# A change to a kernel

A Trainium2 kernel in Tile for eight cores. Each change is traced through the code before it is run; then its result is given, and at the end why.

## The inputs

From the reference program:

~~~python
kernel_name = 'mk_conv_seq_d2_conv_nchw256_258f44'
~~~

The reference program's inputs, by name, type and shape, before any split over the cores:

~~~text
x: bfloat16 [4, 256, 64, 64]
L0_conv_theta_w: bfloat16 [128, 256]
L0_conv_theta_b: bfloat16 [128]
L0_conv_phi_w: bfloat16 [128, 256]
L0_conv_phi_b: bfloat16 [128]
L0_conv_g_w: bfloat16 [128, 256]
L0_conv_g_b: bfloat16 [128]
L0_conv_w_w: bfloat16 [256, 128]
L0_conv_w_b: bfloat16 [256]
L0_conv_gamma: bfloat16 [256]
L0_conv_beta: bfloat16 [256]
L1_conv_theta_w: bfloat16 [32, 256]
L1_conv_theta_b: bfloat16 [32]
L1_conv_phi_w: bfloat16 [32, 256]
L1_conv_phi_b: bfloat16 [32]
L1_conv_g_w: bfloat16 [128, 256]
L1_conv_g_b: bfloat16 [128]
L1_conv_out_w: bfloat16 [256, 128]
L1_conv_out_b: bfloat16 [256]
L1_conv_gamma: bfloat16 [1]
~~~

## The kernel

This version passes the check below. Lines that stand in the diff are not repeated here, as marked.

~~~python
from concourse import mybir
import concourse.bass as bass
from concourse.libnrt import logical_to_physical_core_id, PhysicalAddress, get_dma_mask_from_physical
AF = mybir.ActivationFunctionType
ALU = mybir.AluOpType
AX = mybir.AxisListType
BF = mybir.dt.bfloat16
F32 = mybir.dt.float32
NCH = 8
CW = 256
# ... lines 11 to 17 stand in the diff
    r = arm.logical % 8
    base = arm.logical - r
    node = base + dst_rank
    dst = PhysicalAddress.from_phys(logical_to_physical_core_id(node % 128, node // 128, trn_type="TRN2"))
    mask = get_dma_mask_from_physical(arm.pa.phys, dst.phys)
# ... lines 23 to 37 stand in the diff
    for q in range(4):
        SP.dma_start(out=xx[:, :, q * 512:(q + 1) * 512], in_=xin[:, :, q * 512:(q + 1) * 512])
    wnat = T([128, 3, 256], BF, "wnat")
    for i, nm in enumerate(["phi", "theta", "g"]):
        SP.dma_start(out=wnat[:, i, :], in_=ins[f"L0_conv_{nm}_w"][:, :])
    wonat = T([128, 2, 128], BF, "wonat")
    SP.dma_start(out=wonat[:], in_=ins["L0_conv_w_w"].rearrange("(h p) i -> p h i", p=128))
    g1nat = T([128, 256], BF, "g1nat")
    SP.dma_start(out=g1nat[:], in_=ins["L1_conv_g_w"][:, :])
    ownat = T([128, 2, 128], BF, "ownat")
    SP.dma_start(out=ownat[:], in_=ins["L1_conv_out_w"].rearrange("(h p) i -> p h i", p=128))
    pid = SP.partition_id()
    A.preload_act_table_set("natural_log_exp_and_others")
    rowb = T([1, 2, 128], BF, "rowb")
    A.dma_start(out=rowb[:, 0, :], in_=ins["L0_conv_phi_b"].rearrange("(o c) -> o c", o=1))
    A.dma_start(out=rowb[:, 1, :], in_=ins["L0_conv_g_b"].rearrange("(o c) -> o c", o=1))
    ident = T([128, 128], BF, "ident")
    idf = T([128, 128], BF, "idf")
    V.memset(idf[:], 0.0)
    G_.affine_select(out=ident[:], in_=idf[:], compare_op=ALU.not_equal, fill=1.0, base=0,
                     pattern=[[-1, 128]], channel_multiplier=1)
    epsc = T([128, 1], F32, "epsc")
    V.memset(epsc[:], 1e-5)
    shf = T([128, 1], F32, "shf")
# ... lines 62 to 69 stand in the diff
    tb1 = T([128, 1], BF, "tb1")
    G_.memset(tb1[:], 0.0)
    for i, nm in enumerate(["theta", "phi"]):
        for e in range(2):
            G_.dma_start(out=w1nat[64 * e:64 * e + 32, i, :], in_=ins[f"L1_conv_{nm}_w"][:, :])
    G_.dma_start(out=colb[:, 0:1], in_=ins["L0_conv_theta_b"].rearrange("(c o) -> c o", o=1))
    G_.dma_start(out=colb[:, 1:3], in_=ins["L0_conv_gamma"].rearrange("(h c) -> c h", h=2), allow_slow_non_contiguous=True)
    G_.dma_start(out=colb[:, 8:9], in_=ins["L1_conv_gamma"].rearrange("(o c) -> o c", o=1).broadcast_to([128, 1]))
    G_.dma_start(out=colb[:, 3:5], in_=ins["L0_conv_beta"].rearrange("(h c) -> c h", h=2), allow_slow_non_contiguous=True)
    G_.dma_start(out=colb[:, 5:6], in_=ins["L1_conv_g_b"].rearrange("(c o) -> c o", o=1))
    G_.dma_start(out=colb[:, 6:8], in_=ins["L1_conv_out_b"].rearrange("(h c) -> c h", h=2), allow_slow_non_contiguous=True)
    G_.dma_start(out=tb1[0:32, :], in_=ins["L1_conv_theta_b"].rearrange("(c o) -> c o", o=1))
    G_.dma_start(out=tb1[64:96, :], in_=ins["L1_conv_theta_b"].rearrange("(c o) -> c o", o=1))
    colf = T([128, 9], F32, "colf")
    tb1f = T([128, 1], F32, "tb1f")
    gT = T([128, 4, 132], BF, "gT")
    NM = T([128, 2, 97], BF, "NM")
    gamf = colf[:, 8:9]
    kt_rx = T([128, 128], BF, "kt_rx")
# ... lines 89 to 97 stand in the diff
                cc.remote_dma(dst_ap, src_ap, remote_sem=cc.sems[sem], pid=dst.pnc, routing_id=dst.rid,
                              dma_engine_mask=mask)
                cc.wait_inc(cc.sems[sem], bin(mask).count("1"), acquire=[dst_ap])
        def ctile(shape, dt=F32):
            return P("C", shape, dt)
        def dtile(shape, dt=F32):
# ... lines 104 to 136 stand in the diff
        gram(1)
        xpose(3)
        for k in range(2):
            wp = ctile([128, 3, 128], BF)
            for i in range(3):
                PE.transpose(wp[:, i, :], wnat[:, i, k * 128:(k + 1) * 128], ident[:])
            A.activation(out=WT[:, k, :], in_=wp[:].rearrange("p a b -> p (a b)"), func=AF.Copy)
        gram(2)
        wp = dtile([128, 2, 128], BF)
        for h in range(2):
            PE.transpose(wp[:, h, :], wonat[:, h, :], ident[:])
# ... lines 148 to 155 stand in the diff
        U = T([128, 2, 256], BF, "U")
        Up = dtile([128, 2, 128])
        for m in range(2):
            for k in range(2):
                PE.matmul(Up[:, m, :], lhsT=G[:, k, m * 128:(m + 1) * 128], rhs=WT[:, k, 0:128], start=(k == 0), stop=(k == 1))
        vpn = T([1, 128], BF, "vpn")
        vrow = T([1, 384], BF, "vrow")
        V.scalar_tensor_tensor(vpn[:], rowb[:, 0, :], HALF, vps[:, 0:128], ALU.mult, ALU.add)
        V.tensor_copy(vrow[:, 256:384], vps[:, 256:384])
        A.activation(out=U[:, :, 0:128], in_=Up[:], func=AF.Copy)
        ktp = ctile([128, 128])
        PE.matmul(ktp[:], lhsT=rowb[:, 1, :], rhs=vpn[:], start=True, stop=False)
        PE.matmul(ktp[:], lhsT=vrow[:, 256:384], rhs=rowb[:, 0, :], start=False, stop=False)
        for k in range(2):
            PE.matmul(ktp[:], lhsT=WT[:, k, 256:384], rhs=U[:, k, 0:128], start=False, stop=(k == 1))
        KT = T([128, 128], BF, "KT")
        V.tensor_scalar(KT[:], ktp[:], 1.0 / FULL, None, ALU.mult)
        G_.tensor_copy(colf[:], colb[:])
        G_.tensor_copy(tb1f[:], tb1[:])
        G_.memset(gT[:, :, 128:132], 1.0)
        pair_send(kt_rx[:], KT[:], 0)
        Ut = dtile([128, 2, 128])
        for m in range(2):
            for k in range(2):
                PE.matmul(Ut[:, m, :], lhsT=G[:, k, m * 128:(m + 1) * 128], rhs=WT[:, k, 128:256], start=(k == 0), stop=(k == 1))
        A.activation(out=U[:, :, 128:256], in_=Ut[:], func=AF.Copy)
        vtn = T([1, 128], BF, "vtn")
        V.tensor_scalar(vtn[:], vps[:, 128:256], -1.0 / HALF, None, ALU.mult)
        V.tensor_copy(vrow[:, 128:256], vps[:, 128:256])
        mps = ctile([128, 1])
        for k in range(2):
            PE.matmul(mps[:], lhsT=WT[:, k, 128:256], rhs=G[:, k, 256:257], start=(k == 0), stop=(k == 1))
        muc = T([128, 1], BF, "muc")
        V.scalar_tensor_tensor(muc[:], mps[:], 1.0 / HALF, colf[:, 0:1], ALU.mult, ALU.add)
        Pps = dtile([128, 256])
        PE.matmul(Pps[:], lhsT=KT[:], rhs=WoT[:], start=True, stop=False)
# ... lines 192 to 204 stand in the diff
        for k in range(2):
            PE.matmul(ttp[:], lhsT=WT[:, k, 128:256], rhs=U[:, k, 128:256], start=(k == 0), stop=False)
        PE.matmul(ttp[:], lhsT=vrow[:, 128:256], rhs=vtn[:], start=False, stop=True)
        Tc = T([128, 128], BF, "Tc")
        V.tensor_scalar(Tc[:], ttp[:], 1.0 / (8.0 * HALF), None, ALU.mult)
        PE.matmul(Pps[:], lhsT=kt_rx[:], rhs=WoT[:], start=False, stop=True)
        Pb = T([128, 256], BF, "Pb")
        V.tensor_copy(Pb[:], Pps[:])
        PTps = dtile([128, 2, 128])
        for h in range(2):
            PE.matmul(PTps[:, h, :], lhsT=WoT[:, h * 128:(h + 1) * 128], rhs=KT[:], start=True, stop=False)
            PE.matmul(PTps[:, h, :], lhsT=WoT[:, h * 128:(h + 1) * 128], rhs=kt_rx[:], start=False, stop=True)
        PT = T([128, 2, 128], BF, "PT")
        A.activation(out=PT[:], in_=PTps[:], func=AF.Copy)
        theta0(1)
        mub = ctile([128, 4])
        for h in range(2):
            PE.matmul(mub[:, h:h + 1], lhsT=Pb[:, h * 128:(h + 1) * 128], rhs=muc[:], start=True, stop=True)
            PE.matmul(mub[:, 2 + h:3 + h], lhsT=Pb[:, h * 128:(h + 1) * 128], rhs=colb[:, 0:1], start=True, stop=True)
        tpp = dtile([128, 2, 128])
        for h in range(2):
            PE.matmul(tpp[:, h, :], lhsT=Pb[:, h * 128:(h + 1) * 128], rhs=Tc[:], start=True, stop=True)
        stat = T([128, 4], F32, "stat")
        mub_s = T([128, 2], F32, "mub_s")
# ... lines 229 to 235 stand in the diff
            V.scalar_tensor_tensor(scr[:], tpp[:, h, :], 1.0, PT[:, h, :], ALU.mult, ALU.mult, accum_out=qc[:, h:h + 1])
# ... lines 237 to 262 stand in the diff
        V.scalar_tensor_tensor(nms[:], bs[:, 2:4], -1.0, bs[:, 2:4], ALU.mult, ALU.mult)
        var = T([128, 2], F32, "var")
        for h in range(2):
            V.tensor_scalar(var[:, h:h + 1], bs[:, h:h + 1], nms[:, h:h + 1], 0.0, ALU.add, ALU.max)
        lnv = T([128, 2], F32, "lnv")
# ... lines 268 to 281 stand in the diff
        Qps = dtile([128, 320])
        for h in range(2):
            PE.matmul(Qps[:], lhsT=PTs[:, h, :], rhs=W1T[:, h, :], start=(h == 0), stop=(h == 1))
        Q = T([128, 320], BF, "Q")
        V.tensor_copy(Q[:, 96:192], Qps[:, 96:192])
# ... lines 287 to 296 stand in the diff
            w = ctile([128, 224]) if m == 0 else dtile([128, 224])
            PE.matmul(w[:, 0:128], lhsT=wnat[:, 1, m * 128:(m + 1) * 128], rhs=Q[:, 192:320], start=True, stop=False)
            PE.matmul(w[:, 0:128], lhsT=ident[:], rhs=W1T[:, m, 192:320], start=False, stop=True)
# ... lines 300 to 390 stand in the diff
        att = [T([128, 2, 128], BF, f"att{i}") for i in range(2)]
        attT = [T([128, CW], BF, f"attT{i}") for i in range(2)]
        ot = [T([128, 2, CW], BF, f"ot{i}") for i in range(NCH)]
        keys = [pho, phr]
        vals = [gT, g_rx]
        def logits(c, hf, rows=32):
            s = stile([128, 2, 2, CW])
            for u in range(2):
                for e in range(2):
                    rg = 64 * e
                    jt = 2 * u + e
                    PE.matmul(s[:, e, u, :], lhsT=keys[hf][rg:rg + rows, jt * 128:(jt + 1) * 128],
                              rhs=tha[rg:rg + rows, c * CW:(c + 1) * CW], start=True, stop=True)
            return s
        def expo(c, hf, s, bias):
            kw = {"bias": bias} if bias is not None else {}
# ... lines 407 to 447 stand in the diff
            with tc.If(pid == 0):
                for c in range(NCH):
                    for r in range(8):
# ... lines 451 to 477 stand in the diff
                G_.memset(t[96:97, :], 1.0)
            for c in range(NCH):
                for t in range(2):
                    s = stile([128, 2, 512])
                    for hf in range(2):
                        PE.matmul(s[:, hf, :], lhsT=tha[0:32, c * CW + t * 128:c * CW + (t + 1) * 128], rhs=keys[hf][0:32, :], start=True, stop=True)
                    V.tensor_reduce(mx[:, t:t + 1], s[:].rearrange("p f j -> p (f j)"), axis=AX.X, op=ALU.max)
                for e in range(2):
                    V.tensor_scalar(NM[:, :, 32 + 64 * e:33 + 64 * e], mx[:, 0:2].unsqueeze(2), -1.0, None, ALU.mult)
                np_ = dtile([128, 2, 128], BF)
                for t in range(2):
                    PE.transpose(np_[0:97, t, :], NM[:, t, :], ident[:])
                npv = np_[:].rearrange("p t c -> p (t c)")
                for rr in (32, 96):
                    V.tensor_copy(tha[rr:rr + 1, c * CW:(c + 1) * CW], npv[rr:rr + 1, :])
# ... lines 493 to 500 stand in the diff
~~~

## The check

Each version is built for the chip and then run in the instruction-level simulator with its race detector on. The run must end, and the outputs must be finite and agree with the reference within bounds. A version can fail by a data race, a semaphore race, a deadlock, NaN or inf, wrong values, a read of memory that it has not written, or a refusal by the build. The simulator fills memory that was never written with NaN and refuses most reads of bytes that still belong to an earlier tile. Tile gives a tile its slot at its first write; tiles of one tag take their slots in the order in which the code first writes them, while other ready work may be reordered; a deadlock over slots is found when the kernel is built.

## Change 1, to the kernel above

~~~diff
--- before.py
+++ after.py
@@ -11,7 +11,6 @@
 HALF = 2048.0
 FULL = 4096.0
 SHIFT = 45.0
-BOUND = 120.0
 def input_shard_spec():
     return {"x": (("core_a", "core_b"), None, "hbm", None)}
 def _route(arm, dst_rank):
@@ -23,15 +22,20 @@
     return dst, mask
 def kernel(tc, ins, outs):
     nc = tc.nc
-    with tc.sbuf_pool(name="sb", bufs=1) as pool, tc.psum_pool(name="ps", bufs=2) as pp:
+    with tc.sbuf_pool(name="sb", bufs=1) as pool, tc.psum_pool(name="ps", bufs=1) as pp:
         with tc.manual_schedule():
             _body(tc, nc, ins, outs, pool, pp)
 def _body(tc, nc, ins, outs, pool, pp):
     out = outs[0]
     def T(shape, dt, name):
         return pool.tile(shape, dt, name=name)
+    turn = {}
     def P(tag, shape, dt=F32):
-        return pp.tile(shape, dt, tag=tag, name="ps_" + tag)
+        base, n, step = {"E": (0, 4, 1), "S": (0, 2, 2), "C": (4, 2, 1), "D": (6, 2, 1), "X": (0, 2, 1), "Y": (2, 2, 1)}[tag]
+        i = turn.get(tag, 0)
+        turn[tag] = i + 1
+        off = (base + (i % n) * step) * 2048
+        return pp.tile(shape, dt, offset=off, bufs=1, name="ps_" + tag)
     V, A, G_, PE, SP = nc.vector, nc.scalar, nc.gpsimd, nc.tensor, nc.sync
     xx = T([128, 2, 2048], BF, "xx")
     xin = ins["x"][0].rearrange("(k p) a b -> p k (a b)", p=128)
@@ -62,8 +66,8 @@
     V.memset(shf[:], -SHIFT)
     XT = T([128, 16, 257], BF, "XT")
     V.memset(XT[:, :, 256:257], 1.0)
-    one32 = T([32, 1], BF, "one32")
-    V.memset(one32[:], 1.0)
+    ones = T([128, 1], F32, "ones")
+    V.memset(ones[:], 1.0)
     w1nat = T([96, 2, 256], BF, "w1nat")
     G_.memset(w1nat[:], 0.0)
     colb = T([128, 9], BF, "colb")
@@ -89,9 +93,10 @@
     st_rx = T([128, 8, 4], F32, "st_rx")
     phi_rx = T([96, 512], BF, "phi_rx")
     g_rx = T([128, 4, 132], BF, "g_rx")
+    ok_rx = T([128, 8, 1], F32, "ok_rx")
     orx = [T([128, 8, 2, CW], BF, f"orx{k}") for k in range(NCH)]
-    shared = [kt_rx, st_rx, phi_rx, g_rx] + orx
-    with tc.collective(replica_groups=[list(range(8))], shared_outs=[s[:] for s in shared], sems=4 + 2 * NCH) as cc:
+    shared = [kt_rx, st_rx, phi_rx, g_rx, ok_rx] + orx
+    with tc.collective(replica_groups=[list(range(8))], shared_outs=[s[:] for s in shared], sems=6 + 2 * NCH) as cc:
         def pair_send(dst_ap, src_ap, sem):
             for arm in tc.SwitchCoreId([mybir.EngineType.Pool], n=256):
                 dst, mask = _route(arm, (arm.logical % 8) ^ 1)
@@ -104,33 +109,33 @@
             return P("D", shape, dt)
         def stile(shape, dt=F32):
             return P("S", shape, dt)
+        def etile(shape, dt=F32):
+            return P("E", shape, dt)
         wu = dtile([128, 128], BF)
-        for _ in range(20):
+        for _ in range(22):
             PE.transpose(wu[:], ident[:], ident[:])
         WT = T([128, 2, 384], BF, "WT")
         WoT = T([128, 256], BF, "WoT")
         outT = T([128, 256], BF, "outT")
         W1T = T([128, 2, 320], BF, "W1T")
-        tps = {}
+        GG = []
         def xpose(q):
-            if q % 2 == 0:
-                tps[q // 2] = stile([128, 2, 4, 256], BF)
-            tp = tps[q // 2][:, q % 2]
+            tp = P("X", [128, 4, 256], BF)
             for i in range(4):
                 for k in range(2):
                     nt = q * 4 + i
                     PE.transpose(tp[:, i, k * 128:(k + 1) * 128], xx[:, k, nt * 128:(nt + 1) * 128], ident[:])
-                if i == 1:
-                    V.tensor_copy(XT[:, q * 4:q * 4 + 2, 0:256], tp[:, 0:2, :])
-            A.activation(out=XT[:, q * 4 + 2:q * 4 + 3, 0:256], in_=tp[:, 2:3, :], func=AF.Copy)
-            V.tensor_copy(XT[:, q * 4 + 3:q * 4 + 4, 0:256], tp[:, 3:4, :])
+            V.tensor_copy(XT[:, q * 4:q * 4 + 3, 0:256], tp[:, 0:3, :])
+            A.activation(out=XT[:, q * 4 + 3:q * 4 + 4, 0:256], in_=tp[:, 3:4, :], func=AF.Copy)
         def gram(q):
+            if q == 0:
+                GG.append(P("Y", [128, 512]))
+                GG.append(P("Y", [128, 512]))
             for i in range(4):
                 nt = q * 4 + i
-                PE.matmul(GG[:, 0, 0:257], lhsT=XT[:, nt, 0:128], rhs=XT[:, nt, :], start=(nt == 0), stop=(nt == 15))
-                PE.matmul(GG[:, 1, 0:257], lhsT=XT[:, nt, 128:256], rhs=XT[:, nt, :], start=(nt == 0), stop=(nt == 15))
+                for k in range(2):
+                    PE.matmul(GG[k][:, 0:257], lhsT=XT[:, nt, k * 128:(k + 1) * 128], rhs=XT[:, nt, :], start=(nt == 0), stop=(nt == 15))
         xpose(0)
-        GG = stile([128, 2, 512])
         xpose(1)
         gram(0)
         xpose(2)
@@ -148,8 +153,8 @@
         A.activation(out=WoT[:], in_=wp[:].rearrange("p a b -> p (a b)"), func=AF.Copy)
         gram(3)
         G = T([128, 2, 257], BF, "G")
-        V.tensor_copy(G[:, 0, :], GG[:, 0, 0:257])
-        A.activation(out=G[:, 1, :], in_=GG[:, 1, 0:257], func=AF.Copy)
+        V.tensor_copy(G[:, 0, :], GG[0][:, 0:257])
+        A.activation(out=G[:, 1, :], in_=GG[1][:, 0:257], func=AF.Copy)
         vps = ctile([1, 384])
         for k in range(2):
             PE.matmul(vps[:], lhsT=G[:, k, 256:257], rhs=WT[:, k, :], start=(k == 0), stop=(k == 1))
@@ -192,13 +197,11 @@
         th0 = T([128, 2048], BF, "th0")
         thps = {}
         def theta0(q):
-            if q % 2 == 0:
-                thps[q // 2] = stile([128, 2, 512])
-            tp = thps[q // 2][:, q % 2, :]
+            tp = thps[q] = etile([128, 512])
             for k in range(2):
-                PE.matmul(tp, lhsT=WT[:, k, 128:256], rhs=xx[:, k, q * 512:(q + 1) * 512], start=(k == 0), stop=(k == 1))
+                PE.matmul(tp[:], lhsT=WT[:, k, 128:256], rhs=xx[:, k, q * 512:(q + 1) * 512], start=(k == 0), stop=(k == 1))
         def theta0_evac(q):
-            A.activation(out=th0[:, q * 512:(q + 1) * 512], in_=thps[q // 2][:, q % 2, :], func=AF.Copy)
+            A.activation(out=th0[:, q * 512:(q + 1) * 512], in_=thps[q][:], func=AF.Copy)
         theta0(0)
         theta0_evac(0)
         ttp = ctile([128, 128])
@@ -229,7 +232,6 @@
         ptbs = T([128, 2], F32, "ptbs")
         A.activation(out=mub_s[:], in_=mub[:, 0:2], func=AF.Square, scale=0.3535533905932738)
         A.activation(out=stat[:, 2:4], in_=mub[:, 0:2], func=AF.Copy, scale=0.125)
-        A.activation(out=ptbs[:], in_=mub[:, 2:4], func=AF.Copy)
         scr = T([128, 128], BF, "scr")
         qc = T([128, 2], F32, "qc")
         for h in range(2):
@@ -237,26 +239,27 @@
         V.tensor_tensor(stat[:, 0:2], qc[:], mub_s[:], ALU.add)
         inc = cc.remote_dma_broadcast_einops(st_rx[:], stat[:], remote_sem=cc.sems[1], repeat="R p f -> S p R f")
         cc.wait_inc(cc.sems[1], inc, acquire=[st_rx[:]])
+        theta0(2)
+        theta0_evac(1)
         for k in range(2):
             wp = ctile([128, 320], BF)
             for i in range(2):
                 PE.transpose(wp[:, i * 96:(i + 1) * 96], w1nat[:, i, k * 128:(k + 1) * 128], ident[0:96, 0:96])
             PE.transpose(wp[:, 192:320], g1nat[:, k * 128:(k + 1) * 128], ident[:])
             V.tensor_copy(W1T[:, k, :], wp[:])
-        theta0(2)
-        theta0_evac(1)
+        theta0_evac(2)
         theta0(3)
-        theta0_evac(2)
+        theta0_evac(3)
+        wp = dtile([128, 2, 128], BF)
+        for h in range(2):
+            PE.transpose(wp[:, h, :], ownat[:, h, :], ident[:])
         phps = []
-        for q in range(4):
-            if q % 2 == 0:
-                pt2 = stile([128, 2, 512])
-            t = pt2[0:96, q % 2, :]
-            phps.append(t)
+        def phi_first(q):
+            phps.append(etile([128, 512]))
             for k in range(2):
-                PE.matmul(t, lhsT=W1T[:, k, 96:192], rhs=xx[:, k, q * 512:(q + 1) * 512], start=(k == 0), stop=False)
-            if q == 0:
-                theta0_evac(3)
+                PE.matmul(phps[q][0:96, :], lhsT=W1T[:, k, 96:192], rhs=xx[:, k, q * 512:(q + 1) * 512], start=(k == 0), stop=False)
+        for q in range(3):
+            phi_first(q)
         bs = T([128, 4], F32, "bs")
         V.tensor_reduce(bs[:], st_rx[:].rearrange("p r f -> p f r"), axis=AX.X, op=ALU.add)
         nms = T([128, 2], F32, "nms")
@@ -268,14 +271,16 @@
         rstd = T([128, 2], F32, "rstd")
         A.activation(out=lnv[:], in_=var[:], func=AF.Ln, bias=epsc[:])
         A.activation(out=rstd[:], in_=lnv[:], func=AF.Exp, scale=-0.5)
+        A.activation(out=outT[:], in_=wp[:].rearrange("p a b -> p (a b)"), func=AF.Copy, scale=gamf)
+        A.activation(out=ptbs[:], in_=mub[:, 2:4], func=AF.Copy)
         PTs = T([128, 2, 128], BF, "PTs")
         for h in range(2):
             V.tensor_scalar(PTs[:, h, :], PT[:, h, :], rstd[:, h:h + 1], colf[:, 1 + h:2 + h], ALU.mult, ALU.mult)
         dco = T([128, 2], F32, "dco")
         scl = T([128, 2], F32, "scl")
         dcb = T([128, 2], BF, "dcb")
+        G_.tensor_tensor(scl[:], rstd[:], colf[:, 1:3], ALU.mult)
         G_.tensor_tensor(dco[:], ptbs[:], bs[:, 2:4], ALU.subtract)
-        G_.tensor_tensor(scl[:], rstd[:], colf[:, 1:3], ALU.mult)
         G_.tensor_tensor(dco[:], dco[:], scl[:], ALU.mult)
         G_.tensor_tensor(dco[:], dco[:], colf[:, 3:5], ALU.add)
         G_.tensor_copy(dcb[:], dco[:])
@@ -287,10 +292,31 @@
         A.activation(out=Q[:, 192:320], in_=Qps[:, 192:320], func=AF.Copy)
         A.activation(out=Q[:, 0:96], in_=Qps[:, 0:96], func=AF.Copy)
         phi = T([96, 512], BF, "phi")
-        for q in range(4):
-            PE.matmul(phps[q], lhsT=Q[:, 96:192], rhs=th0[:, q * 512:(q + 1) * 512], start=False, stop=True)
-            V.tensor_reduce(phi[:, q * 128:(q + 1) * 128].rearrange("p (y x) -> p y x", y=4),
-                            phps[q].rearrange("p (y dy x dx) -> p y x dy dx", y=4, dy=2, dx=2), axis=AX.XY, op=ALU.max)
+        pev = [T([128, 512], BF, f"pev{i}") for i in range(3)]
+        pmx = [T([128, 256], BF, f"pmx{i}") for i in range(3)]
+        def pool_psum(dst, src):
+            V.tensor_reduce(dst.rearrange("p (y x) -> p y x", y=4),
+                            src.rearrange("p (y dy x dx) -> p y x dy dx", y=4, dy=2, dx=2), axis=AX.XY, op=ALU.max)
+        def pool_sbuf(dst, i, np_):
+            v = pev[i][0:np_].rearrange("p (y dy r) -> p y dy r", y=4, dy=2)
+            V.tensor_tensor(pmx[i][0:np_].rearrange("p (y r) -> p y r", y=4), v[:, :, 0, :], v[:, :, 1, :], ALU.max)
+            w = pmx[i][0:np_].rearrange("p (r dx) -> p r dx", dx=2)
+            V.tensor_tensor(dst, w[:, :, 0], w[:, :, 1], ALU.max)
+        def phi_second(q):
+            PE.matmul(phps[q][0:96, :], lhsT=Q[:, 96:192], rhs=th0[:, q * 512:(q + 1) * 512], start=False, stop=True)
+        csum = T([96, 1], F32, "csum")
+        negc = T([96, 1], F32, "negc")
+        phi_second(0)
+        phi_second(1)
+        phi_first(3)
+        phi_second(3)
+        phi_second(2)
+        A.activation(out=pev[0][0:96, :], in_=phps[3][0:96, :], func=AF.Copy)
+        pool_psum(phi[:, 0:128], phps[0][0:96, :])
+        pool_psum(phi[:, 128:256], phps[1][0:96, :])
+        V.tensor_reduce(csum[:], phi[:, 0:128], axis=AX.X, op=ALU.add)
+        pool_sbuf(phi[:, 384:512], 0, 96)
+        pool_psum(phi[:, 256:384], phps[2][0:96, :])
         pair_send(phi_rx[:], phi[:], 2)
         Wc = T([128, 2, 224], BF, "Wc")
         for m in range(2):
@@ -300,91 +326,63 @@
             PE.matmul(w[:, 128:224], lhsT=wnat[:, 1, m * 128:(m + 1) * 128], rhs=Q[:, 0:96], start=True, stop=False)
             PE.matmul(w[:, 128:224], lhsT=ident[:], rhs=W1T[:, m, 0:96], start=False, stop=True)
             A.activation(out=Wc[:, m, :], in_=w[:], func=AF.Copy)
-        cps = ctile([128, 2])
-        for k in range(2):
-            PE.matmul(cps[0:96, 0:1], lhsT=W1T[:, k, 0:96], rhs=dcb[:, k:k + 1], start=(k == 0), stop=(k == 1))
-        for k in range(2):
-            PE.matmul(cps[:, 1:2], lhsT=W1T[:, k, 192:320], rhs=dcb[:, k:k + 1], start=(k == 0), stop=(k == 1))
-        thb = T([96, 1], F32, "thb")
-        A.activation(out=thb[:], in_=cps[0:96, 0:1], func=AF.Identity, bias=tb1f[0:96, :])
-        gbc = T([128, 1], BF, "gbc")
-        A.activation(out=gbc[:], in_=cps[:, 1:2], func=AF.Identity, bias=colf[:, 5:6])
+        A.activation(out=negc[:], in_=csum[:], func=AF.Copy, scale=-1.0 / 128.0)
         gpl = T([128, 512], BF, "gpl")
         tha = T([97, 2048], BF, "tha")
-        thsq = T([32, 2048], BF, "thsq")
-        phsq = T([32, 1024], BF, "phsq")
         pho = T([97, 512], BF, "pho")
         phr = T([97, 512], BF, "phr")
-        csum = T([96, 1], F32, "csum")
-        negc = T([96, 1], F32, "negc")
-        phs = T([96, 512], BF, "phs")
         gps = {}
         def theta(q):
-            tp = ctile([128, 512]) if q % 2 == 0 else dtile([128, 512])
+            tp = ctile([128, 512])
             for k in range(2):
                 PE.matmul(tp[0:96, :], lhsT=Wc[:, k, 128:224], rhs=xx[:, k, q * 512:(q + 1) * 512], start=(k == 0), stop=(k == 1))
             A.activation(out=tha[0:96, q * 512:(q + 1) * 512], in_=tp[0:96, :], func=AF.Identity, bias=thb[:])
-            G_.tensor_tensor(thsq[:, q * 512:(q + 1) * 512], tha[0:32, q * 512:(q + 1) * 512], tha[0:32, q * 512:(q + 1) * 512], ALU.mult)
         def gmm(q):
-            if q % 2 == 0:
-                gps[q // 2] = stile([128, 2, 512])
-            gp = gps[q // 2][:, q % 2, :]
+            gps[q] = etile([128, 512])
             for k in range(2):
-                PE.matmul(gp, lhsT=Wc[:, k, 0:128], rhs=xx[:, k, q * 512:(q + 1) * 512], start=(k == 0), stop=(k == 1))
-            V.tensor_reduce(gpl[:, q * 128:(q + 1) * 128].rearrange("p (y x) -> p y x", y=4),
-                            gp.rearrange("p (y dy x dx) -> p y x dy dx", y=4, dy=2, dx=2), axis=AX.XY, op=ALU.max)
+                PE.matmul(gps[q][:], lhsT=Wc[:, k, 0:128], rhs=xx[:, k, q * 512:(q + 1) * 512], start=(k == 0), stop=(k == 1))
+        gmm(0)
+        gmm(1)
+        cps = dtile([128, 2])
+        for k in range(2):
+            PE.matmul(cps[0:96, 0:1], lhsT=W1T[:, k, 0:96], rhs=dcb[:, k:k + 1], start=(k == 0), stop=(k == 1))
+        for k in range(2):
+            PE.matmul(cps[:, 1:2], lhsT=W1T[:, k, 192:320], rhs=dcb[:, k:k + 1], start=(k == 0), stop=(k == 1))
+        thb = T([96, 1], F32, "thb")
+        gbc = T([128, 1], BF, "gbc")
+        A.activation(out=thb[:], in_=cps[0:96, 0:1], func=AF.Identity, bias=tb1f[0:96, :])
+        A.activation(out=pev[1][:], in_=gps[0][:], func=AF.Copy)
+        V.tensor_scalar(pho[0:96, :], phi[:], negc[:], None, ALU.add)
+        pool_psum(gpl[:, 128:256], gps[1][:])
         theta(0)
-        theta(1)
-        gmm(0)
-        A.activation(out=phs[:], in_=phi[:], func=AF.Copy, accum_out=csum[:])
-        A.activation(out=negc[:], in_=csum[:], func=AF.Copy, scale=-1.0 / 512.0)
-        gmm(1)
-        V.tensor_scalar(pho[0:96, :], phi[:], negc[:], None, ALU.add)
-        theta(2)
-        A.activation(out=phsq[:, 0:512], in_=phi[0:32, :], func=AF.Square, bias=negc[0:32, :])
-        V.tensor_scalar(phr[0:96, :], phi_rx[:], negc[:], None, ALU.add)
-        A.activation(out=phsq[:, 512:1024], in_=phi_rx[0:32, :], func=AF.Square, bias=negc[0:32, :])
         gmm(2)
         gmm(3)
-        theta(3)
-        nps = ctile([128, 24])
-        for i in range(8):
-            PE.matmul(nps[:, 16 + i:17 + i], lhsT=phsq[:, i * 128:(i + 1) * 128], rhs=one32[:], start=True, stop=True)
-        for i in range(16):
-            PE.matmul(nps[:, i:i + 1], lhsT=thsq[:, i * 128:(i + 1) * 128], rhs=one32[:], start=True, stop=True)
-        nmx = T([128, 2], BF, "nmx")
+        A.activation(out=pev[2][:], in_=gps[2][:], func=AF.Copy)
+        pool_sbuf(gpl[:, 0:128], 1, 128)
+        pool_psum(gpl[:, 384:512], gps[3][:])
+        pool_sbuf(gpl[:, 256:384], 2, 128)
+        V.tensor_scalar(phr[0:96, :], phi_rx[:], negc[:], None, ALU.add)
+        pst = dtile([128, 256], BF)
+        for h in range(2):
+            PE.transpose(pst[:, h * 128:(h + 1) * 128], PTs[:, h, :], ident[:])
+        A.activation(out=gbc[:], in_=cps[:, 1:2], func=AF.Identity, bias=colf[:, 5:6])
+        Psc = T([128, 256], BF, "Psc")
+        A.activation(out=Psc[:], in_=pst[:], func=AF.Copy)
         gtp = dtile([128, 4, 128], BF)
-        for q in range(4):
+        for q in (1, 0, 3, 2):
             PE.transpose(gtp[:, q, :], gpl[:, q * 128:(q + 1) * 128], ident[:])
         V.tensor_copy(gT[:, :, 0:128], gtp[:])
         pair_send(g_rx[:], gT[:], 3)
-        V.tensor_reduce(nmx[:, 1:2], nps[:, 16:24], axis=AX.X, op=ALU.max)
-        V.tensor_reduce(nmx[:, 0:1], nps[:, 0:16], axis=AX.X, op=ALU.max)
-        rps = ctile([1, 2, 128])
-        for i in range(2):
-            PE.matmul(rps[:, i, :], lhsT=nmx[:, i:i + 1], rhs=ident[:], start=True, stop=True)
-        rmx = T([1, 2], F32, "rmx")
-        V.tensor_reduce(rmx[:], rps[:], axis=AX.X, op=ALU.max)
-        flag = T([1, 1], mybir.dt.int32, "flag")
-        V.tensor_scalar(flag[:], rmx[:, 0:1], rmx[:, 1:2], BOUND * BOUND, ALU.mult, ALU.is_lt)
-        fps = ctile([128, 2])
-        wp = dtile([128, 2, 128], BF)
-        for h in range(2):
-            PE.transpose(wp[:, h, :], ownat[:, h, :], ident[:])
-        A.activation(out=outT[:], in_=wp[:].rearrange("p a b -> p (a b)"), func=AF.Copy, scale=gamf)
-        pst = dtile([128, 256], BF)
-        for h in range(2):
-            PE.transpose(pst[:, h * 128:(h + 1) * 128], PTs[:, h, :], ident[:])
-        Psc = T([128, 256], BF, "Psc")
-        A.activation(out=Psc[:], in_=pst[:], func=AF.Copy)
-        for h in range(2):
-            PE.matmul(fps[:, h:h + 1], lhsT=outT[:, h * 128:(h + 1) * 128], rhs=gbc[:], start=True, stop=True)
+        fps = dtile([128, 2])
         fpss = T([128, 2], F32, "fpss")
-        A.activation(out=fpss[:], in_=fps[:], func=AF.Copy)
         fin = T([128, 2], F32, "fin")
-        G_.tensor_scalar(fin[:], colf[:, 6:8], gamf, None, ALU.mult)
-        G_.tensor_tensor(fin[:], fin[:], fpss[:], ALU.add)
-        G_.tensor_tensor(fin[:], fin[:], dco[:], ALU.add)
+        def final_bias():
+            for h in range(2):
+                PE.matmul(fps[:, h:h + 1], lhsT=outT[:, h * 128:(h + 1) * 128], rhs=gbc[:], start=True, stop=True)
+            V.tensor_copy(fpss[:], fps[:])
+            G_.tensor_scalar(fin[:], colf[:, 6:8], gamf, None, ALU.mult)
+            G_.tensor_tensor(fin[:], fin[:], fpss[:], ALU.add)
+            G_.tensor_tensor(fin[:], fin[:], dco[:], ALU.add)
         mx = T([128, 4], F32, "mx")
         rl = T([128, NCH, 2], F32, "rl")
         PTl = [T([128, 2, 4, CW], BF, f"PTl{i}") for i in range(2)]
@@ -407,41 +405,44 @@
             A.activation(out=PTl[c % 2][:, hf], in_=s[:].rearrange("p e u i -> p (e u) i"), func=AF.Exp, **kw)
         apss = {}
         def pv(c):
-            apss[c] = ctile([128, 2, 132])
             for t in range(2):
+                ap_ = apss[c, t] = ctile([128, 132])
                 n = 0
                 for hf in range(2):
                     for sl in range(4):
                         jt = 2 * (sl % 2) + sl // 2
-                        PE.matmul(apss[c][:, t, 0:129], lhsT=PTl[c % 2][:, hf, sl, t * 128:(t + 1) * 128],
+                        PE.matmul(ap_[:, 0:129], lhsT=PTl[c % 2][:, hf, sl, t * 128:(t + 1) * 128],
                                   rhs=vals[hf][:, jt, 0:129], start=(n == 0), stop=(n == 7))
                         n += 1
-        def norm(c):
-            V.reciprocal(rl[:, c, :], apss[c][:, :, 128])
-            for t in range(2):
-                V.tensor_scalar(att[c % 2][:, t, :], apss[c][:, t, 0:128], rl[:, c, t:t + 1], None, ALU.mult)
+                V.reciprocal(rl[:, c, t:t + 1], ap_[:, 128:129])
+                V.tensor_scalar(att[c % 2][:, t, :], ap_[:, 0:128], rl[:, c, t:t + 1], None, ALU.mult)
         ops = {}
+        def out_first(c):
+            ops[c] = dtile([128, 2, CW])
         def tpose(c):
             tp = dtile([128, 2, 128], BF)
             for t in range(2):
                 PE.transpose(tp[:, t, :], att[c % 2][:, t, :], ident[:])
             V.tensor_copy(attT[c % 2][:], tp[:].rearrange("p t c -> p (t c)"))
-        def outp(c):
-            op = dtile([128, 2, CW])
+        def out_mm(c, h, last):
+            if not last:
+                PE.matmul(ops[c][:, h, :], lhsT=Psc[:, h * 128:(h + 1) * 128], rhs=th0[:, c * CW:(c + 1) * CW], start=True, stop=False)
+            else:
+                PE.matmul(ops[c][:, h, :], lhsT=outT[:, h * 128:(h + 1) * 128], rhs=attT[c % 2][:], start=False, stop=True)
+        def out_evac(c):
             for h in range(2):
-                PE.matmul(op[:, h, :], lhsT=Psc[:, h * 128:(h + 1) * 128], rhs=th0[:, c * CW:(c + 1) * CW], start=True, stop=False)
-                PE.matmul(op[:, h, :], lhsT=outT[:, h * 128:(h + 1) * 128], rhs=attT[c % 2][:], start=False, stop=True)
-            for h in range(2):
-                V.scalar_tensor_tensor(ot[c][:, h, :], op[:, h, :], fin[:, h:h + 1], xx[:, h, c * CW:(c + 1) * CW], ALU.add, ALU.add)
-        def send(c):
+                V.scalar_tensor_tensor(ot[c][:, h, :], ops[c][:, h, :], fin[:, h:h + 1], xx[:, h, c * CW:(c + 1) * CW], ALU.add, ALU.add)
+        def send(c, slow=False):
             for arm in tc.SwitchCoreId([mybir.EngineType.Pool], n=256):
                 r = arm.logical % 8
                 if r == 0:
-                    cc.wait_inc(cc.sems[4 + c], 3 * 16, acquire=[orx[c][:, 1:4]])
-                    cc.wait_inc(cc.sems[4 + NCH + c], 4 * 8, acquire=[orx[c][:, 4:8]])
+                    if not slow:
+                        cc.wait_inc(cc.sems[4 + c], 3 * 16, acquire=[orx[c][:, 1:4]])
+                        cc.wait_inc(cc.sems[4 + NCH + c], 4 * 8, acquire=[orx[c][:, 4:8]])
                     continue
                 dst, mask = _route(arm, 0)
-                cc.remote_dma(orx[c][:, r, :, :], ot[c][:], remote_sem=cc.sems[4 + c + (0 if r < 4 else NCH)], pid=dst.pnc,
+                sem = 5 + 2 * NCH if slow else 4 + c + (0 if r < 4 else NCH)
+                cc.remote_dma(orx[c][:, r, :, :], ot[c][:], remote_sem=cc.sems[sem], pid=dst.pnc,
                               routing_id=dst.rid, dma_engine_mask=mask)
         def stores():
             ov = out.rearrange("b (h p) y x -> p b h (y x)", p=128)
@@ -451,27 +452,51 @@
                         b, hf = r // 2, r % 2
                         src = ot[c][:] if r == 0 else orx[c][:, r, :, :]
                         SP.dma_start(out=ov[:, b, :, hf * 2048 + c * CW:hf * 2048 + (c + 1) * CW], in_=src)
-        safe = nc.values_load(flag[0:1, 0:1], min_val=0, max_val=1)
-        with tc.If(safe) as cmp:
-            s0 = logits(0, 0)
-            s1 = logits(0, 1)
-            for c in range(NCH + 1):
-                if c < NCH:
-                    expo(c, 0, s0, shf[:])
-                    if c + 1 < NCH:
-                        s0 = logits(c + 1, 0)
-                if c >= 1:
-                    tpose(c - 1)
-                    outp(c - 1)
-                    send(c - 1)
-                if c < NCH:
-                    expo(c, 1, s1, shf[:])
-                    if c + 1 < NCH:
-                        s1 = logits(c + 1, 1)
-                    pv(c)
-                    norm(c)
-            stores()
-        with cmp.Else():
+        s0 = logits(0, 0)
+        expo(0, 0, s0, shf[:])
+        s1 = logits(0, 1)
+        expo(0, 1, s1, shf[:])
+        theta(1)
+        final_bias()
+        s0 = logits(1, 0)
+        s1 = logits(1, 1)
+        for c in range(1, NCH + 1):
+            pv(c - 1)
+            if c < NCH:
+                expo(c, 0, s0, shf[:])
+            if c + 1 < NCH:
+                s0 = logits(c + 1, 0)
+            out_first(c - 1)
+            for h in range(1):
+                out_mm(c - 1, h, False)
+            tpose(c - 1)
+            if c < NCH:
+                expo(c, 1, s1, shf[:])
+            if c + 1 < NCH:
+                s1 = logits(c + 1, 1)
+            out_mm(c - 1, 0, True)
+            out_mm(c - 1, 1, False)
+            out_mm(c - 1, 1, True)
+            out_evac(c - 1)
+            send(c - 1)
+            if c in (1, 3):
+                theta(2 + c // 2)
+        stores()
+        okt = T([128, 2 * NCH], F32, "okt")
+        okc = T([128, 1], F32, "okc")
+        rlv = rl[:].rearrange("p c t -> p (c t)")
+        V.tensor_scalar(okt[:], rlv, 1e-30, None, ALU.is_gt)
+        V.scalar_tensor_tensor(okt[:], rlv, 1e28, okt[:], ALU.is_lt, ALU.mult, accum_out=okc[:])
+        inc = cc.remote_dma_broadcast_einops(ok_rx[:], okc[:], remote_sem=cc.sems[4 + 2 * NCH], repeat="R p f -> S p R f")
+        cc.wait_inc(cc.sems[4 + 2 * NCH], inc, acquire=[ok_rx[:]])
+        okp = ctile([1, 8])
+        PE.matmul(okp[:], lhsT=ones[:], rhs=ok_rx[:].rearrange("p r f -> p (r f)"), start=True, stop=True)
+        oks = T([1, 1], F32, "oks")
+        V.tensor_reduce(oks[:], okp[:], axis=AX.X, op=ALU.add)
+        bad = T([1, 1], mybir.dt.int32, "bad")
+        V.tensor_scalar(bad[:], oks[:], 8.0 * 128 * 2 * NCH - 0.5, None, ALU.is_lt)
+        redo = nc.values_load(bad[0:1, 0:1], min_val=0, max_val=1)
+        with tc.If(redo):
             G_.memset(NM[:], 0.0)
             for t in (pho, phr):
                 G_.memset(t[32:33, :], 1.0)
@@ -493,8 +518,14 @@
                 for hf in range(2):
                     expo(c, hf, logits(c, hf, 33), None)
                 pv(c)
-                norm(c)
                 tpose(c)
-                outp(c)
-                send(c)
+                out_first(c)
+                for h in range(2):
+                    out_mm(c, h, False)
+                    out_mm(c, h, True)
+                out_evac(c)
+                send(c, slow=True)
+            for arm in tc.SwitchCoreId([mybir.EngineType.Pool], n=256):
+                if arm.logical % 8 == 0:
+                    cc.wait_inc(cc.sems[5 + 2 * NCH], NCH * (3 * 16 + 4 * 8), acquire=[o[:, 1:8] for o in orx])
             stores()
~~~

### Trace

1. The diff in order.
- `BOUND` is removed. The PSUM pool goes to `bufs=1`, and `P` gives fixed offsets: E banks 0-3, S pairs 0-1 and 2-3, C banks 4-5, D banks 6-7, X banks 0-1, Y banks 2-3, with `turn[tag]` counting tile() calls.
- `one32` becomes `ones` [128,1] F32. `ok_rx` is added and semaphores go from 4+16 to 6+16.
- `xpose` uses X and `gram` uses two Y tiles. `theta0` uses E.
- `ptbs` is read from `mub` later. The W1T tiles and theta0 calls are reordered, `ownat` transposes move earlier, and the phi tiles go to E.
- `scl` and `dco` swap. Pooling is split between PSUM and SBUF paths (`pev`, `pmx`).
- `negc` comes from 128 columns. The norm guard is removed, and `cps`, `pst`, `fps` use D.
- `pv` uses one C tile per t, and the output loop is reordered.
- `okt`, `okc`, `bad` and `If(redo)` replace the guard, with a slow send on semaphore 21.

2. Bank shapes. X is 4*256*2 = 2048 bytes, one bank. Y and E are 512*4 = 2048, one bank. S is 2*512*4 = 4096, two banks, matching step 2. `out_first` is 2*256*4 = 2048. Offsets reach 7*2048+2048 = 16384, the whole 16 KiB. No tile leaves its bank or pair.

3. xpose and gram. X tiles q=0..3 go to banks 0,1,0,1. xpose(2) must wait for the two copies of xpose(0), both written earlier. `GG` sits in banks 2 and 3, one accumulation group per bank, started at nt=0 and stopped at nt=15. The Trainium skill's PSUM page says `first_mm` clears bits over the whole bank in the written quadrants; with one group per bank nothing is lost. `GG` is read into `G` before theta0(2) takes bank 2. XT columns 0:3 and 3:4 of each group are all written.

4. E tiles before pooling. theta0(0..3) take banks 0,1,2,3. phi_first(0) takes bank 0 after `theta0_evac(0)`, phi_first(1) bank 1 after evac(1), and phi_first(2) bank 2 after evac(2); all three evacuations stand earlier in the code. phi_first(3) takes bank 3 after evac(3). gmm(0..3) then reuse banks 0..3, each after its pooling read: `pool_psum(phi[:, 0:128], phps[0][0:96, :])` and its fellows, and the pev[0] copy for phps[3]. These orders hold.

5. C tiles around `mub`. Does anything take the bank of `mub` before its last read? The code writes `mub = ctile([128, 4])`; call its turn j, in bank 4 + (j mod 2). The next ctile calls are in the W1T loop, `wp = ctile([128, 320], BF)`: k=0 is turn j+1, the other bank; k=1 is turn j+2, the same bank as `mub`. `mub` covers bytes 0-15 and `wp` bytes 0-639 of that bank, so they overlap. No ctile call stands between: `tpp` is a dtile, theta0(2) an etile, and the rest are SBUF tiles. The parity of j does not matter, since n=2.

6. Last read of `mub`. `mub_s` and `stat[:, 2:4]` read columns 0:2 before the loop. The old `A.activation(out=ptbs[:], in_=mub[:, 2:4], func=AF.Copy)` there is removed and now stands after the `rstd` and `outT` activations. So `mub` stays live past the first write of wp k=1, which is `PE.transpose(wp[:, i * 96:(i + 1) * 96], ...)`.

7. Could the two queues still untangle? Taking its bytes, wp k=1 must wait until `mub` is free, and that needs the `ptbs` copy on ScalarE. PE stands at wp k=1. ScalarE in code order has `theta0_evac(1)`, `theta0_evac(2)`, `theta0_evac(3)`, `lnv`, `rstd`, `outT`, `ptbs`. Evac(1) and evac(2) can run, since theta0(2) is issued before the loop. Evac(3) needs theta0(3), which stands after wp k=1 on PE. The Trainium skill's PSUM page calls the ScalarE queue strict FIFO, and its TensorE page says MATMULs keep program order, with only LDWEIGHTS pulled ahead. The body also sits under `with tc.manual_schedule():`. So `ptbs` waits for evac(3), evac(3) for theta0(3), theta0(3) behind wp k=1, and wp k=1 for `ptbs`: a closed cycle. `outT` adds a second arc, since its D transposes also come after the loop.

8. Might overlap instead be ordered by trace position, so that wp k=1 waits only for reads already written? Then `ptbs` would read bytes taken by another tile, which would be refused or give wrong bias terms. That is no pass either. A slot is given at first write and freed after all accessors, so the cycle is the expected form, found while building.

9. D tiles. From `tpp` on: tpp, ownat wp, Qps, w(m=1), cps, pst, gtp, fps alternate over two banks. gtp takes the bank of cps after `gbc` reads it, and fps takes the bank of pst after `Psc`. In the main loop ops and tpose alternate; ops of c is evacuated before ops of c+1. These close.

10. Output loop. theta(1) covers columns 512-1023, chunks 2-3, before logits(2). theta(2) at c=1 covers chunks 4-5 before logits(4) at c=3. theta(3) at c=3 (2+3//2=3) covers chunks 6-7 before logits(6) at c=5. In `out_mm`, h=0 finishes before h=1's start clears the bank's bits.

11. Semaphores. Indices run to 5+16 = 21 with 22 allocated. The slow path waits 8*(48+32) = 640 on semaphore 21, matching three 16-count senders and four 8-count senders over eight chunks, consistent with the fast path's counts. `okc` has its own semaphore 20 and `ok_rx` its own buffer.

12. Guard arithmetic. A sum of 8*128*16 = 16384 good entries is compared with 16383.5. `ones` is F32 like `ok_rx`. Nothing fails here on the printed lines.

13. Weighing. The cycle in step 7 holds whatever the data and does not rest on timing: `ptbs` is the last reader of `mub`, yet the second W1T tile needs that bank earlier. The forecast is a deadlock over the C bank, probably found at build; a refused stale read is the lesser alternative.

Verdict before the run: it deadlocks (chance of passing: 5 in 100).

### Result

The version deadlocked.

~~~text
concourse.bass_interp.DeadlockException: Deadlock detected!
Tile ps_C_902 (needed by I-903, InstMatmult from kernel.py::247) is waiting for a slot of tag 'offset=8192 bytes=2048 bufs=1 align_bytes=32' of pool 'ps' (bufs=1); all of that tag's slots are held by ps_C_873.
If the tiles on a line above must be live at the same time, raise bufs= for their tag or give some of them another tag.
If tiles on the same bytes must be live at the same time, give one of them other bytes, for example with offset= or a larger ring window.
Core 0, ins I-904, InstMatmult from kernel.py::247 deadlocked waiting for instruction I-903, InstMatmult from kernel.py::247 to start in instruction I-904
Core 0, ins I-905, InstMatmult from kernel.py::248 deadlocked waiting for instruction I-903, InstMatmult from kernel.py::247 to start in instruction I-905
Core 0, ins I-905, InstMatmult from kernel.py::248 deadlocked waiting for instruction I-904, InstMatmult from kernel.py::247 to start in instruction I-905
Core 0, ins I-906, InstTensorCopy from kernel.py::249 deadlocked waiting for instruction I-903, InstMatmult from kernel.py::247 to complete in instruction I-906
Core 0, ins I-906, InstTensorCopy from kernel.py::249 deadlocked waiting for instruction I-905, InstMatmult from kernel.py::248 to complete in instruction I-906
Core 0, ins I-906, InstTensorCopy from kernel.py::249 deadlocked waiting for instruction I-904, InstMatmult from kernel.py::247 to complete in instruction I-906
Core 0, ins I-909, InstMatmult from kernel.py::202 deadlocked waiting for instruction I-905, InstMatmult from kernel.py::248 to start in instruction I-909
Core 0, ins I-910, InstMatmult from kernel.py::202 deadlocked waiting for instruction I-909, InstMatmult from kernel.py::202 to start in instruction I-910
Core 0, ins I-911, InstActivation from kernel.py::204 deadlocked waiting for instruction I-910, InstMatmult from kernel.py::202 to complete in instruction I-911
[cut]
~~~

## Trying a fix

Step 7 found this fault. ps_C_902 is the second W1T `wp`, first written by I-903, and ps_C_873 is `mub` in the bank at offset 8192. I-911 is `theta0_evac(3)`, ahead of the moved `ptbs` copy. The fix tried is to put that copy back before the loop.

~~~diff
--- before.py
+++ after.py
@@ -233,4 +233,5 @@
         A.activation(out=mub_s[:], in_=mub[:, 0:2], func=AF.Square, scale=0.3535533905932738)
         A.activation(out=stat[:, 2:4], in_=mub[:, 0:2], func=AF.Copy, scale=0.125)
+        A.activation(out=ptbs[:], in_=mub[:, 2:4], func=AF.Copy)
         scr = T([128, 128], BF, "scr")
         qc = T([128, 2], F32, "qc")
@@ -273,5 +274,4 @@
         A.activation(out=rstd[:], in_=lnv[:], func=AF.Exp, scale=-0.5)
         A.activation(out=outT[:], in_=wp[:].rearrange("p a b -> p (a b)"), func=AF.Copy, scale=gamf)
-        A.activation(out=ptbs[:], in_=mub[:, 2:4], func=AF.Copy)
         PTs = T([128, 2, 128], BF, "PTs")
         for h in range(2):
~~~

All three reads of `mub` now precede the second W1T tile on ScalarE and need only matmuls already issued, so its bank comes free. No tile, byte or count is added. The remaining C, D and E reuses each follow their last reader in the code. The risk left is a fault that the deadlock hid, chiefly in the redo path, whose slow sends rewrite `orx` without a printed order after core 0's first stores. Chance of passing: 80 in 100.

The patched version passed the check.

The pass confirms that the earlier `ptbs` copy frees `mub`'s slot, and the build now completes; the patched version was not run on a chip. The patch cures the fault and gives up only the copy's later place in the ScalarE order. A place right after `theta0_evac(1)`, still before the W1T loop, should do too. The result does not show whether the redo path ran, so the forecast's `orx` risk stays open.

## Why change 1 failed

The deciding rule is Tile's slot rule, which the message bears out: a tile gets its slot only once every access to the previous holder is done. `mub` is the seventh `ctile`, turn 6, and the k=1 `wp` is turn 8, so both take bank 4. Before the change the pool also gave tag C two slots, but the `ptbs` copy stood before the loop and ended `mub`'s use in time.

On a chip. The build stops while the instructions are being ordered, so no program exists and nothing reaches a chip.

The trace in hindsight. Steps 5 to 7 decided it, and they hold: the same bank after two turns, the late last read, and the two queues that cannot untangle.

The result settles the doubt of step 8: the builder waits for the slot instead of letting the read see another tile's bytes. It also settles step 13's "probably found at build". The patched version passed with the `ptbs` copy moved and nothing else, so no second fault showed in the check.

To carry over. When a read of a PSUM tile is moved later, count the turns of its rotating slot between the old and new places, and check whether a tile that reuses the slot is written on a queue whose later work the moved read must follow.
